# A change to a kernel

A Trainium2 kernel in raw Bass. Each change is traced through the code before it is run; then its result is given, and at the end why.

## The inputs

From the reference program:

~~~python
kernel_name = 'mk_metaformer_d4_conv_nchw256_r4_1cf09a'
~~~

The reference program's inputs, by name, type and shape:

~~~text
x: float32 [16, 64, 16, 16]
L0_conv_conv_up_w: float32 [32, 64, 3, 3]
L0_conv_conv_up_b: float32 [32]
L0_conv_centroids: float32 [32, 64]
L0_conv_upfc_w: float32 [64, 2048]
L0_conv_upfc_b: float32 [64]
L0_conv_t1_w: float32 [64, 128, 1, 1]
L0_conv_t1_b: float32 [64]
L0_conv_t2_w: float32 [64, 64, 1, 1]
L0_conv_t2_b: float32 [64]
L0_ffn_attention_mask: float32 [8, 1, 1, 1024]
L0_ffn_wr: float32 [64, 1]
L0_ffn_br: float32 [1]
L0_ffn_w1: float32 [64, 256]
L0_ffn_b1: float32 [256]
L0_ffn_w2: float32 [256, 64]
L0_ffn_b2: float32 [64]
L1_conv_w1: float32 [32, 64]
L1_conv_w2: float32 [64, 32]
L1_conv_w_enc: float32 [1, 64]
L1_conv_b_enc: float32 [1]
L1_ffn_gate_w: float32 [64, 16]
L1_ffn_gate_b: float32 [16]
L1_ffn_w1: float32 [16, 64, 128]
L1_ffn_w2: float32 [16, 64, 128]
L1_ffn_w3: float32 [16, 128, 64]
L2_conv_wq: float32 [128, 64]
L2_conv_wdw: float32 [64, 1, 3, 3]
L2_conv_wpw: float32 [256, 64]
L2_conv_wout: float32 [64, 128]
L2_conv_bout: float32 [64]
L2_ffn_Wr: float32 [64, 8]
L2_ffn_br: float32 [8]
L2_ffn_ln_g: float32 [8, 64]
L2_ffn_ln_b: float32 [8, 64]
L2_ffn_W1: float32 [8, 64, 256]
L2_ffn_b1: float32 [8, 256]
L2_ffn_W2: float32 [8, 256, 64]
L2_ffn_b2: float32 [8, 64]
L3_conv_w: float32 [64, 64, 3, 3]
L3_ffn_Wr: float32 [64, 8]
L3_ffn_br: float32 [8]
L3_ffn_W1: float32 [8, 64, 128]
L3_ffn_b1: float32 [8, 128]
L3_ffn_W2: float32 [8, 128, 64]
L3_ffn_b2: float32 [8, 64]
L3_ffn_gamma: float32 [64]
L3_ffn_beta: float32 [64]
~~~

## The kernel

This version passes the check below. Parts that the changes do not touch are left out, as marked.

~~~python
from contextlib import ExitStack, contextmanager
import concourse.bass as bass
from concourse import mybir
F32 = mybir.dt.float32
F32R = mybir.dt.float32r
I32 = mybir.dt.int32
ALU = mybir.AluOpType
ACT = mybir.ActivationFunctionType
X_AXIS = mybir.AxisListType.X
P = 128
B, C, H, W = 16, 64, 16, 16
PIX = H * W
TOK = B * PIX
NT = TOK // P
G = 4
TG = NT // G
BG = B // G
QG = BG // 2
CHUNK = 512
NCHUNK = TOK // CHUNK
PADW = W + 2
# ... lines 22 to 27 left out
E3, H3 = 8, 128
HEADS, DH = 8, 16
INNER = HEADS * DH
def build(nc, a, out):
    ctx = ExitStack()
    with ctx:
# ... lines 34 to 75 left out
        ps = ctx.enter_context(nc.psum_tensor("ps", [P, 8, 512], F32))
        ident = sb("ident", [P, P])
# ... lines 78 to 81 left out
        X = sb("X", [P, NT, C])
        XIN = sb("XIN", [P, B // 2, PIX])
        U = sb("U", [P, NT, C])
        Y = XIN[:, :, :].rearrange("p q s -> p (q s)").rearrange("p (t c) -> p t c", c=C)
        tok_tmp = [sb(f"tok_tmp{i}", [P, TG, C]) for i in range(2)]
        tok_split = [sb(f"tok_split{i}", [P, TG, 2, C], F32R) for i in range(2)]
        tokT = sb("tokT", [P, TOK], F32R)
# ... lines 89 to 242 left out
        conv_copy = [sb(f"conv_copy{i}", [P, 2, PIX], region="last") for i in range(2)]
# ... lines 244 to 248 left out
        w1_8 = sb("w1_8", [P, E3, 2, H3], F32R, region="last")
        w2_8 = sb("w2_8", [P, E3, C], region="last")
# ... lines 251 to 254 left out
        im = [sb(f"im{i}", [B, E3], region="last") for i in range(8)]
        i1 = [sb(f"i1_{i}", [B, 1], region="last") for i in range(4)]
# ... lines 257 to 264 left out
        packed = sb("packed", [P, 4], I32, region="last")
        wsel = sb("wsel", [P, 2 * B], region="last")
        b1u = sb("b1u", [P, 2, B], region="last")
        b2u = sb("b2u", [P, B // 2], region="last")
        w1_pick = [sb(f"w1_pick{i}", [P, 2, H3], F32R, region="last") for i in range(8)]
        w2_pick = [sb(f"w2_pick{i}", [P, C], region="last") for i in range(8)]
        gelu_buf = [hid_buf[i // 2][:, (i % 2) * PIX:(i % 2 + 1) * PIX] for i in range(8)]
        sum_copy = [sb(f"sum_copy{i}", [P, PIX], region="last") for i in range(2)]
# ... lines 273 to 300 left out
        def wdma(eng, key, dst, src):
# ... lines 302 to 304 left out
            with nc.allow_non_contiguous_dma(reason="small weights"):
                eng.dma_start(dst, src).then_inc(w_loaded[key][0], 16)
# ... lines 307 to 337 left out
        s_cu, s_t, s_fc = [[sem(f"w_{part}_{step}") for step in ("ps", "copied")] for part in ("cu", "t", "fc")]
# ... lines 339 to 345 left out
        def xt_scalar(act):
            for g in range(G):
                act.wait_ge(s["xt_ps"], g + 1)
                act.activation(X[:, g * TG:(g + 1) * TG, :].rearrange("p t c -> p (t c)"), ps[:, 4 + g, :],
                               ACT.Copy).then_inc(s["xt_done"], 1)
# ... lines 351 to 367 left out
        def w0_scalar(act):
            act.wait_ge(s_cu[0], 1)
            src = ps[0:C, 0, 0:9 * K0].rearrange("p (t k) -> p t k", k=K0)
# ... lines 371 to 380 left out
        def fc_scalar(act):
            act.wait_ge(s_fc[0], 1)
            act.activation(fcT[:, :, :].rearrange("p j c -> p (j c)"), ps[:, 2:4, :].rearrange("p a b -> p (a b)"),
                           ACT.Copy).then_inc(s_fc[1], 1)
# ... lines 385 to 396 left out
        def ln_stats_of(dve, g, x_sem, var_sem, per=1):
            dve.wait_ge(*x_sem(per * (g + 1)))
            ln_stats(dve, g, X[:, g * TG:(g + 1) * TG, :], var_sem)
            dve.wait_ge(*var_sem(g + 1))
        def ln_rstd(pool, g, eps, ready, done):
            t0, t1_ = g * TG, (g + 1) * TG
            pool.wait_ge(*ready(g + 1))
            pool.tensor_tensor(nmean[:, t0:t1_], mean2x[:, t0:t1_], neghalf[:, t0:t1_], ALU.mult)
            plink(pool.tensor_scalar(vpe[:, t0:t1_], var[:, t0:t1_], eps, None, ALU.add))
            plink(pool.tensor_tensor(rstd[:, t0:t1_], vpe[:, t0:t1_], neghalf[:, t0:t1_], ALU.pow))
            pool.tensor_tensor(nmr[:, t0:t1_], nmean[:, t0:t1_], rstd[:, t0:t1_], ALU.mult).then_inc(done.sem, 1)
# ... lines 408 to 418 left out
        def ln_norm(act, g, rstd_sem, u_sem, src=X, dst=None, by_dve=TG // 2):
            act.wait_ge(*rstd_sem(g + 1))
            for t in range(by_dve, TG):
                tt = g * TG + t
                last = act.activation(U[:, tt, :] if dst is None else dst[:, t, :], src[:, tt, :], ACT.Identity,
                                      bias=nmr[:, tt:tt + 1], scale=rstd[:, tt:tt + 1])
            last.then_inc(u_sem.sem, 1)
# ... lines 426 to 448 left out
        def chunk_norm(act, i, rstd_sem, u_sem, src=X, dst=U):
# ... lines 450 to 454 left out
        def chunk_splits(dve, u_sem, fs_sem, ps_sem, groups):
            for g in groups:
# ... lines 457 to 459 left out
                split(dve, tok_split[g % 2], U[:, g * TG:(g + 1) * TG, :], fs_sem)
        def ln_norm_vector(dve, g, rstd_sem, u_sem, src=X, dst=None, by_dve=TG // 2):
            if by_dve:
                dve.wait_ge(*rstd_sem(g + 1))
            for t in range(by_dve):
                tt = g * TG + t
                last = dve.tensor_scalar(U[:, tt, :] if dst is None else dst[:, t, :], src[:, tt, :], rstd[:, tt:tt + 1],
                                         nmr[:, tt:tt + 1], ALU.mult, ALU.add)
            if by_dve:
                vlink(last)
            dve.wait_ge(*u_sem(g + 1))
# ... lines 471 to 481 left out
        def to_padded(act, bank, xp, qi, done, extra_wait=None):
            v = ps[:, bank, :].rearrange("p (h r y x) -> p h r y x", h=2, r=2, x=W)
            for half in range(2):
                dst = xp[:, 2 * qi:2 * qi + 2, :].rearrange("p r (y x) -> p r y x", x=PADW)
# ... lines 486 to 512 left out
        def c0_vector(dve):
# ... lines 514 to 526 left out
            def norm(g):
# ... lines 528 to 531 left out
                ln_center(dve, g, X[:, sl, :], xc[:, :, :]).then_inc(m["c0_xc"].sem, 1)
# ... lines 533 to 558 left out
        def c0_scalar(act):
            act.wait_ge(s["consts"], NCONST)
            wwait(act, "b_cu")
            def padded(g):
# ... lines 563 to 565 left out
                dst = padded_pair[g % 2][:, :, :].rearrange("p q (y x) -> p q y x", x=PADW)
                act.activation(dst[:, :, 1:1 + H, 1:1 + W], ps[:, 1, :].rearrange("p (q y x) -> p q y x", q=2, x=W),
                               ACT.Copy).then_inc(m["c0_xp"].sem, 1)
# ... lines 569 to 580 left out
            def feature(g):
                act.wait_ge(*m["c0_ft_ps"](g + 1))
                act.activation(tokP[:, g * CHUNK:(g + 1) * CHUNK], ps[:, 0, :], ACT.Copy).then_inc(m["c0_ft"].sem, 1)
# ... lines 584 to 592 left out
        def c0_tensor(pe):
# ... lines 594 to 603 left out
            def conv(g):
# ... lines 605 to 608 left out
                for step in range(5):
                    for part in range(2):
# ... lines 611 to 614 left out
                        for q in range(2):
                            for r in range(2):
                                cols = slice((2 * q + part) * K0, (2 * q + part + 1) * K0)
# ... lines 618 to 620 left out
            def logits_t(g):
# ... lines 622 to 626 left out
                for r in range(2):
                    for h in range(2):
                        dst = ps[:, 6, :].rearrange("p (q h r k) -> p h r q k", q=2, h=2, r=2)[:, h, r, :, :]
# ... lines 630 to 657 left out
        def u_vector(dve):
# ... lines 659 to 680 left out
            for two in range(2):
                for i in range(2):
                    ev = e1[half(i)].rearrange("p q (k two) -> p two q k", two=2)[:, two, :, :]
                    iv = ps[half(i), 4, 0:2 * P].rearrange("p (q k two) -> p two q k", two=2, k=K0 // 2)[:, two, :, :]
                    dst = upn2[half(two), :, :].rearrange("p k (q r) -> p r q k", r=2)[:, i, :, :]
# ... lines 686 to 696 left out
            for q in range(2):
                src = ps[half(q), 1, 0:B].rearrange("p (g q r) -> p q g r", q=2, r=2)[:, q, :, :]
# ... lines 699 to 706 left out
        def u_tensor(pe):
# ... lines 708 to 722 left out
            for i in range(2):
                for r in range(2):
                    dst = ps[0:C, 5, 0:B].rearrange("p (a i r) -> p a r i", a=2, r=2)[:, i, r, :]
# ... lines 726 to 737 left out
        def t_tensor(pe):
            def hidden(g):
                if g >= 2:
                    pe.wait_ge(*m["t_h"](g - 1))
                for r in range(2):
                    for q in range(2):
                        last = pe.matmul(ps[half(q), T_HID[g % 2][r], 0:PIX], t1a_t[half(r), :],
                                         tokP[half(r), (2 * g + q) * PIX:(2 * g + q + 1) * PIX], start=True, stop=True)
                last.then_inc(m["t_h_ps"].sem, 1)
            def outp(g):
                pe.wait_ge(*m["t_h"](g + 1))
                if g >= 1:
                    pe.wait_ge(*m["t_o"](g))
                for q in range(2):
                    for r in range(2):
                        last = pe.matmul(ps[half(r), 4 + q, 0:PIX], t2_t[half(q), :], mlp_hid[g % 2][half(q), r, :], start=True, stop=True)
                last.then_inc(m["t_o_ps"].sem, 1)
            def back(g):
                pe.wait_ge(*m["t_o"](g + 1))
                if g >= 2:
                    pe.wait_ge(*m["x1"](g - 1))
                for q in range(2):
                    for h in range(2):
                        last = pe.transpose(ps[:, g % 2, (2 * q + h) * P:(2 * q + h + 1) * P],
                                            mlp_out[g % 2][:, q, h * P:(h + 1) * P], ident[:, :])
                last.then_inc(m["t_b_ps"].sem, 1)
# ... lines 764 to 814 left out
        def ln_pool(pool, eps, var_sem, rstd_sem):
            for g in range(G):
                ln_rstd(pool, g, eps, var_sem, rstd_sem)
        def ln_vector(dve, rstd_sem, u_sem, fs_sem, ps_sem, extra=None, by_dve=TG // 2):
            for g in range(G):
                sl = slice(g * TG, (g + 1) * TG)
                ln_norm_vector(dve, g, rstd_sem, u_sem, by_dve=by_dve)
                if g >= 2:
                    dve.wait_ge(*ps_sem(2 * (g - 1)))
                split(dve, tok_split[g % 2], U[:, sl, :], fs_sem)
# ... lines 825 to 842 left out
        def ln_scalar(act, rstd_sem, u_sem, ps_sem, ft_sem, first_wait=(), sums=None, by_dve=TG // 2):
            ln_norm(act, 0, rstd_sem, u_sem, by_dve=by_dve)
            for g in range(G):
                if g + 1 < G:
                    ln_norm(act, g + 1, rstd_sem, u_sem, by_dve=by_dve)
# ... lines 848 to 850 left out
                for j in (2 * g, 2 * g + 1):
                    act.wait_ge(*ps_sem(j + 1))
                    if sums is None:
                        act.activation(tokT[:, j * CHUNK:(j + 1) * CHUNK], ps[:, j % 2, :], ACT.Copy).then_inc(ft_sem.sem, 1)
                        continue
                    for r in range(2):
                        src, dst = [x.rearrange("p (h r s) -> p r h s", h=2, r=2)[:, r, :, :]
# ... lines 858 to 860 left out
        def f_pool(pool):
            ln_pool(pool, 1e-5, m["f_var"], m["f_rstd"])
            for g in range(G):
                sl = slice(g * TG, (g + 1) * TG)
                pool.wait_ge(*m["f_fs"](g + 1))
                pool.tensor_tensor(X[:, sl, :], X[:, sl, :], U[:, sl, :], ALU.add).then_inc(m["f_u"].sem, 1)
        YB = (6, 5, 6, 5)
        def f_vector(dve):
# ... lines 869 to 876 left out
            dve.scalar_tensor_tensor(tk[:, 0:PIX], tk[:, 0:PIX], -2.9e38, wl[:, :], ALU.is_le, ALU.mult).then_inc(m["f_mask"].sem, 1)
# ... lines 878 to 882 left out
            for g in range(G):
# ... lines 884 to 889 left out
                dve.tensor_tensor(X[:, sl, :], X[:, sl, :], Y[:, sl, :], ALU.add).then_inc(m["x2"].sem, 1)
# ... lines 891 to 903 left out
        def f_scalar(act):
# ... lines 905 to 907 left out
            def gelu(j):
                for hc in range(2):
                    act.wait_ge(*m["f_h_ps"](2 * j + hc + 1))
                    if j >= 4:
                        act.wait_ge(*m["f_y_ps"](j // 2 - 1))
                    act.activation(ffn_hid[j % 4][:, hc, :], ps[:, HID0[j % 2] + hc, :], ACT.Gelu_apprx_tanh,
                                   bias=b_f1[:, hc:hc + 1]).then_inc(m["f_h"].sem, 1)
            def move(g):
                act.wait_ge(*m["f_y_ps"](g + 1))
                if g >= 2:
                    act.wait_ge(*m["f_yt_ps"](g - 1))
                act.activation(ffn_outT[g % 2][:, :], ps[:, 4, :], ACT.Identity, bias=b_f2[:, :]).then_inc(m["f_y"].sem, 1)
# ... lines 920 to 929 left out
        def f_tensor(pe):
            def logits(g):
                if g == 0:
                    pe.wait_ge(s_wr, 1)
                for b in range(BG * g, BG * (g + 1)):
                    j, r = b // 2, b % 2
                    cols = tokT[:, j * CHUNK:(j + 1) * CHUNK].rearrange("p (h r s) -> p r h s", h=2, r=2)[:, r, :, :]
# ... lines 937 to 945 left out
            def hidden(j):
                for hc in range(2):
                    if j >= 2:
                        pe.wait_ge(*m["f_h"](2 * (j - 2) + hc + 1))
                    for part in range(2):
                        last = pe.matmul(ps[:, HID0[j % 2] + hc, :], f1[:, part, hc * P:(hc + 1) * P],
                                         tokT[:, j * CHUNK:(j + 1) * CHUNK], start=(part == 0), stop=(part == 1))
                    last.then_inc(m["f_h_ps"].sem, 1)
            def outp(g):
                pe.wait_ge(*m["f_h"](4 * g + 4))
                if g >= 1:
                    pe.wait_ge(*m["f_y"](g))
                for hc in range(2):
                    for jj in range(2):
                        last = pe.matmul(ps[jj * C:(jj + 1) * C, 4, :], f2[:, hc, :], ffn_hid[(2 * g + jj) % 4][:, hc, :],
                                         start=(hc == 0), stop=(hc == 1))
                last.then_inc(m["f_y_ps"].sem, 1)
            def back(g):
                pe.wait_ge(*m["f_y"](g + 1))
                if g >= 2:
                    pe.wait_ge(*m["f_yb"](g - 1))
                for t in range(4):
                    dst = ps[:, YB[g], :].rearrange("p (j t c) -> p t j c", j=2, c=C)[:, t, :, :]
                    last = pe.matmul(dst, ffn_outT[g % 2][:, t * P:(t + 1) * P], ident[:, :], is_transpose=True)
                last.then_inc(m["f_yt_ps"].sem, 1)
# ... lines 971 to 1013 left out
        def v_vector(dve):
# ... lines 1015 to 1038 left out
            for g in range(G):
# ... lines 1040 to 1046 left out
                dve.tensor_tensor(X[:, sl, :], X[:, sl, :], xc, ALU.add).then_inc(m["x3"].sem, 1)
# ... lines 1048 to 1050 left out
        def v_scalar(act):
# ... lines 1052 to 1055 left out
            act.activation(ba[0][:, :, :].rearrange("p b k -> p (b k)"), ps[0:C, 1, 0:C], ACT.Sigmoid,
                           bias=b_enc[:, :]).then_inc(m["v_a"].sem, 1)
# ... lines 1058 to 1108 left out
        def router_logits(dve, mm, rts, half, ne, bias, bank, rescale=None):
# ... lines 1110 to 1155 left out
        def router_move(act, mm, half, bank):
            act.wait_ge(*mm["dt_ps"](half + 1))
            act.activation(disp_rows[:, half * 2 * P:(half + 1) * 2 * P], ps[:, bank, 0:2 * P], ACT.Copy).then_inc(mm["dt"].sem, 1)
        def router_store(sp, mm, ne, chunks, half, stored):
# ... lines 1160 to 1166 left out
            sp.wait_ge(stored, 16 * (chunks[-1] + 1))
        def router_load(sp, mm, ne, i, landed):
            pairs = ne // 4
            dram = disp_dram[0 if ne == E1 else 1]
            for k in range(2):
                if i >= 1:
                    sp.wait_ge(*mm["w"](2 + (i - 1) * 2 * pairs + (k + 1) * pairs))
                for r in range(2):
                    src = dram[i, r * 2 * pairs + k * pairs:r * 2 * pairs + (k + 1) * pairs, :]
                    sp.dma_start(disp_all[r * C:(r + 1) * C, k, 0:pairs, :],
                                 src.unsqueeze(0).to_broadcast([C, pairs, CHUNK])).then_inc(landed[k], 16)
# ... lines 1178 to 1224 left out
        def e1_weights_scalar(act, step):
# ... lines 1226 to 1228 left out
            act.activation(w12[:, 0, k, 4 * i:4 * i + 4, :], w12_raw[:, k, 4 * i:4 * i + 4, :], ACT.Copy).then_inc(s_w12h, 1)
# ... lines 1230 to 1254 left out
                              ALU.add).then_inc(mm["ta"].sem, 1)
# ... lines 1256 to 1314 left out
        def prep_scalar(act, e):
# ... lines 1316 to 1321 left out
            else:
                act.activation(w1_6[:, 0, f, :], w1_raw[:, f, :], ACT.Copy, scale=lng[:, f:f + 1]).then_inc(prep["hi"].sem, 1)
        E1_BY_DVE = (0, 0, 0, TG // 2)
        def e1_front(dve, g):
# ... lines 1326 to 1328 left out
            split(dve, tok_split[g % 2], U[:, g * TG:(g + 1) * TG, :], e1["fs"])
        def e1_vector(dve):
# ... lines 1331 to 1335 left out
            dve.sem_inc(mm["ta"].sem, 1)
# ... lines 1337 to 1351 left out
            def chunk(i, prev):
                for e in range(E1):
                    gate(i, e)
                    if prev is not None:
# ... lines 1356 to 1361 left out
                        for step in STEPS_AT.get(e, ()):
                            chunk_stats(dve, prev, X, m["d_var"], step)
                    if e % 4 == 3:
                        for p in (e // 2 - 3, e // 2 - 2):
                            if p >= 0:
                                weigh(i, p)
                            elif prev is not None:
                                weigh(prev, PAIRS1 + p)
                    if prev is None:
# ... lines 1371 to 1379 left out
            for step in range(STEPS):
                chunk_stats(dve, NCHUNK - 1, X, m["d_var"], step)
        def e1_scalar(act):
            mm = e1
            for g in range(G + 1):
                if g < G:
                    ln_norm(act, g, mm["rstd"], mm["xu"], by_dve=E1_BY_DVE[g])
                if g >= 1:
                    for j in (2 * g - 2, 2 * g - 1):
                        act.wait_ge(*mm["ft_ps"](j + 1))
                        act.activation(tokT[:, j * CHUNK:(j + 1) * CHUNK], ps[:, j % 2, :], ACT.Copy).then_inc(mm["ft"].sem, 1)
# ... lines 1391 to 1393 left out
            def chunk(i, prev, second=False):
                for e in range(E1):
# ... lines 1396 to 1398 left out
                    if prev is None:
                        prep_scalar(act, e)
                    if prev is None and e == 1:
# ... lines 1402 to 1404 left out
                    if e == 15 and prev is not None:
# ... lines 1406 to 1408 left out
            with act.Fori(2, NCHUNK) as i:
                chunk(i, i - 1)
            chunk_norm(act, NCHUNK - 1, m["d_rstd"], m["d_u"])
        def e1_tensor(pe):
# ... lines 1413 to 1421 left out
            def hidden(i, e):
                for k in range(2):
                    pe.wait_ge(*mm[("act", "m1")[k]](i * E1 + (e + 1)))
                    for part in range(2):
                        last = pe.matmul(ps[:, 2 * k + e % 2, :], w12[:, part, k, EXPERT1[e], :], tokT[:, bass.ts(i, CHUNK)],
                                         start=(part == 0), stop=(part == 1))
                    last.then_inc(mm[("h_ps", "h2_ps")[k]].sem, 1)
            pe.wait_ge(s_w12, 8)
            hidden(0, 0)
            hidden(0, 1)
# ... lines 1432 to 1435 left out
            def outp(i, q):
                pe.wait_ge(*mm["m1"](i * E1 + (4 * q + 6)))
                for p in (2 * q, 2 * q + 1):
                    pe.wait_ge(*mm["w"](i * PAIRS1 + (p + 1)))
                    for f in range(2):
                        e = 2 * p + f
                        last = pe.matmul(ps[f * C:(f + 1) * C, 4 + p % 2, :], w3[:, EXPERT1[e], :], hid_buf[e % 8][:, :],
                                         start=True, stop=True)
                    last.then_inc(mm["o_ps"].sem, 1)
            def chunk(i, prev):
                for e in range(E1):
                    if prev is not None or e >= 2:
                        hidden(i, e)
                    if e == 2 and prev == 0:
                        router_transpose(pe, mm, route1, 1, (5, 6))
                    if e == 6 and prev is not None:
                        back(prev)
                    if e % 4 == 3:
                        if e >= 7:
                            outp(i, e // 4 - 1)
                        elif prev is not None:
                            outp(prev, E1 // 4 - 1)
            def back(i):
                pe.wait_ge(*mm["acc"](1 + (i + 1) * (PAIRS1 - 1)))
                pe.wait_ge(*mm["ta"](i + 1))
                for t in range(4):
                    last = pe.transpose(ps[:, 7, t * P:(t + 1) * P], out_acc[:, t * P:(t + 1) * P], ident[:, :])
                last.then_inc(mm["t_ps"].sem, 1)
# ... lines 1464 to 1466 left out
            outp(NCHUNK - 1, E1 // 4 - 1)
            back(NCHUNK - 1)
# ... lines 1469 to 1473 left out
        def d_sync(sp):
# ... lines 1475 to 1479 left out
            wdma(sp, "datt", b_o[:, :], a["L2_conv_bout"].unsqueeze(0).to_broadcast([P, C]))
# ... lines 1481 to 1525 left out
        def d_vector(dve):
# ... lines 1527 to 1570 left out
            for g in range(G):
# ... lines 1572 to 1574 left out
                dve.tensor_tensor(X[:, sl, :], X[:, sl, :], ps[:, 4 + g % 2, :].rearrange("p (t c) -> p t c", c=C),
# ... lines 1576 to 1580 left out
        def e2_front(dve, g):
            ln_norm_vector(dve, g, e2["rstd"], e2["xu"])
            if g >= 2:
                dve.wait_ge(*e2["ft_ps"](2 * (g - 1)))
            split(dve, tok_split[g % 2], U[:, g * TG:(g + 1) * TG, :], e2["fs"])
        def d_scalar(act):
            def padded(g):
                if g >= 2:
                    act.wait_ge(*m["d_cv_ps"](2 * (g - 1)))
                for j in range(2):
                    act.wait_ge(*m["d_ft_ps"](2 * g + j + 1))
                    act.activation(tokT[:, (2 * g + j) * CHUNK:(2 * g + j + 1) * CHUNK], ps[:, j, :], ACT.Copy)
# ... lines 1593 to 1599 left out
            def q_move(g):
                for j in range(2):
                    act.wait_ge(*m["d_qt_ps"](2 * g + j + 1))
                    act.activation(q_T[:, (2 * g + j) * CHUNK:(2 * g + j + 1) * CHUNK], ps[:, j, :], ACT.Copy).then_inc(m["d_qt"].sem, 1)
            def kd(j):
# ... lines 1605 to 1607 left out
                act.activation(kv_in[j % 2][:, :], ps[:, 4, :], ACT.Copy).then_inc(m["d_kd"].sem, 1)
            def kexp(j):
# ... lines 1610 to 1612 left out
                act.activation(v_tok[j % 2][:, :, :].rearrange("p t c -> p (t c)"), ps[:, 6, :], ACT.Copy).then_inc(m["d_v"].sem, 1)
                act.wait_ge(*m["d_km"](j + 1))
                for r in range(2):
                    b = 2 * j + r
                    last = act.activation(k_exp[j % 2][:, r * PIX:(r + 1) * PIX], ps[:, 5, r * PIX:(r + 1) * PIX], ACT.Exp,
                                          bias=nkm[:, b:b + 1], accum_out=ksum[:, b:b + 1])
                last.then_inc(m["d_ke"].sem, 1)
            def kt(j):
                act.wait_ge(*m["d_kt_ps"](j + 1))
                act.activation(k_tok[j % 2][:, :, :].rearrange("p t c -> p (t c)"), ps[:, 7, :], ACT.Copy).then_inc(m["d_kt"].sem, 1)
# ... lines 1623 to 1638 left out
            for j in range(NCHUNK):
# ... lines 1640 to 1642 left out
                act.activation(k_exp[j % 2][:, :], ps[:, 2 + j % 2, :], ACT.Gelu).then_inc(m["d_g"].sem, 1)
                if j % 2 == 1 and j >= 5:
                    ln_norm(act, j // 2 - 2, e2["rstd"], e2["xu"])
        def d_tensor(pe):
# ... lines 1647 to 1653 left out
            def qlog(g):
                for j in range(2):
# ... lines 1656 to 1658 left out
                    for t in range(4):
                        lhs = tokT[:, (2 * g + j) * CHUNK + t * P:(2 * g + j) * CHUNK + (t + 1) * P]
                        for part in range(2):
                            last = pe.matmul(ps[:, 2 + j, t * P:(t + 1) * P], lhs, wq[:, part, :], start=(part == 0), stop=(part == 1))
# ... lines 1663 to 1724 left out
            def att(j):
# ... lines 1726 to 1729 left out
                for r in range(2):
                    b = 2 * j + r
                    image = lambda cols: cols.rearrange("p (h r s) -> p r h s", h=2, r=2)[:, r, :, :]
                    last = pe.matmul(image(ps[:, 2 + j % 2, :]), CTX[:, b, :], image(q_T[:, j * CHUNK:(j + 1) * CHUNK]),
# ... lines 1734 to 1757 left out
        def e2_sync(sp):
# ... lines 1759 to 1761 left out
            wdma(sp, "e2s", b_gw_6[:, :], a["L2_ffn_br"].unsqueeze(0).to_broadcast([P, E2]))
# ... lines 1763 to 1778 left out
        def e2_pool(pool):
            wwait(pool, "datt")
            for g in range(G):
                sl = slice(g * TG, (g + 1) * TG)
                pool.wait_ge(*m["d_u"](2 * g + 2))
                pool.tensor_tensor(X[:, sl, :], X[:, sl, :], bcm(b_o[:, :], TG), ALU.add).then_inc(m["d_xo"].sem, 1)
# ... lines 1785 to 1794 left out
            def between(i, p):
                if i == 0 and p == 1:
                    pool.wait_ge(*m["q_i8hi"](1))
                    pool.tensor_tensor(w1_8[:, :, 1, :], w1_8raw[:, :, :], w1_8[:, :, 0, :].bitcast(F32), ALU.subtract).then_inc(m["q_i8lo"].sem, 1)
# ... lines 1799 to 1826 left out
        def e2_vector(dve):
            mm = e2
            dve.sem_inc(mm["w"].sem, 2)
            dve.sem_inc(mm["ta"].sem, 1)
# ... lines 1831 to 1836 left out
            dve.tensor_tensor(b1_6[:, :], b1_t[:, :], ps[:, 6, 0:2 * E2], ALU.add).then_inc(prep["bias"].sem, 1)
# ... lines 1838 to 1845 left out
            def chunk(i, prev):
                for p in range(PAIRS2):
                    if prev is None:
# ... lines 1849 to 1852 left out
                    elif prev is not None:
                        weigh(prev, PAIRS2 - 1)
                    if prev is None:
                        continue
                    if p == 1:
                        experts_finish(dve, mm, prev)
                        for step in range(STEPS):
                            chunk_stats(dve, prev, X, m["q_var"], step)
# ... lines 1861 to 1865 left out
            for step in range(STEPS):
                chunk_stats(dve, NCHUNK - 1, X, m["q_var"], step)
        def e2_scalar(act):
            mm = e2
            for g in range(G):
                for j in (2 * g, 2 * g + 1):
                    act.wait_ge(*mm["ft_ps"](j + 1))
                    act.activation(tokT[:, j * CHUNK:(j + 1) * CHUNK], ps[:, j % 2, :], ACT.Copy).then_inc(mm["ft"].sem, 1)
                if g + 2 < G:
                    ln_norm(act, g + 2, mm["rstd"], mm["xu"])
            act.wait_ge(*prep["bias"](1))
            act.sem_inc(mm["act"].sem, 4)
            router_scalar(act, mm, route2, 0)
            def chunk(i, prev):
                for u in range(U2):
# ... lines 1881 to 1883 left out
                    act.activation(hid_buf[u % 8][:, :], ps[:, u % 4, :], ACT.Gelu, bias=b1_6[:, unit:unit + 1]).then_inc(mm["act"].sem, 1)
                    if u == 7 and prev is None:
                        router_move(act, mm, 0, 6)
                    if u == 12 and prev is None:
                        wwait(act, "i8")
                        act.activation(w1_8[:, :, 0, :], w1_8raw[:, :, :], ACT.Copy).then_inc(m["q_i8hi"].sem, 1)
                    if u == 15 and prev is not None:
                        chunk_norm(act, prev, m["q_rstd"], m["q_u"])
            chunk(0, None)
            with act.Fori(1, NCHUNK) as i:
                chunk(i, i - 1)
            chunk_norm(act, NCHUNK - 1, m["q_rstd"], m["q_u"])
        def e2_tensor(pe):
            mm = e2
            ln_tensor(pe, mm["fs"], mm["ft_ps"], mm["ft"], then=lambda g: router_tensor(pe, g, gw2_6, E2, 7, mm["lg_ps"]), fill=bias_tensor)
            def hidden(i, u):
                e, h = EXPERT2[u], u % 2
                pe.wait_ge(*mm["act"](i * U2 + (u + 1)))
                for part in range(2):
                    last = pe.matmul(ps[:, u % 4, :], w1_6[:, part, e, h * P:(h + 1) * P], tokT[:, bass.ts(i, CHUNK)],
                                     start=(part == 0), stop=(part == 1))
                last.then_inc(mm["h_ps"].sem, 1)
# ... lines 1906 to 1908 left out
            def outp(i, p):
                pe.wait_ge(*mm["act"](i * U2 + (4 * p + 8)))
                pe.wait_ge(*mm["w"](i * PAIRS2 + (p + 1)))
                for h in range(2):
                    for r in range(2):
                        u = 4 * p + 2 * r + h
                        last = pe.matmul(ps[r * C:(r + 1) * C, 4 + p % 2, :], w2_6[:, EXPERT2[u], h, :], hid_buf[u % 8][:, :],
                                         start=(h == 0), stop=(h == 1))
                last.then_inc(mm["o_ps"].sem, 1)
            def chunk(i, prev):
                for p in range(PAIRS2):
                    for u in range(4 * p, 4 * p + 4):
                        hidden(i, u)
                    if p == 1 and prev is None:
# ... lines 1923 to 1925 left out
                    if p >= 1:
                        outp(i, p - 1)
                    elif prev is not None:
                        outp(prev, PAIRS2 - 1)
                    if p >= 2 and prev is None:
                        taps_tensor(pe, (9, 15)[p - 2])
                    if p == 1 and prev is not None:
                        back(prev)
            def back(i):
                pe.wait_ge(*mm["acc"](1 + (i + 1) * (PAIRS2 - 1)))
                pe.wait_ge(*mm["ta"](i + 1))
                for t in range(4):
                    last = pe.transpose(ps[:, 7, t * P:(t + 1) * P], out_acc[:, t * P:(t + 1) * P], ident[:, :])
                last.then_inc(mm["t_ps"].sem, 1)
# ... lines 1940 to 1942 left out
            outp(NCHUNK - 1, PAIRS2 - 1)
            back(NCHUNK - 1)
# ... lines 1945 to 1950 left out
        def q_vector(dve):
            for g in range(G):
                xs = X[:, g * TG:(g + 1) * TG, :]
# ... lines 1954 to 1956 left out
        def q_scalar(act):
            def padded(g):
# ... lines 1959 to 1961 left out
                dst = padded_pair[g % 2][:, :, :].rearrange("p q (y x) -> p q y x", x=PADW)
                act.activation(dst[:, :, 1:1 + H, 1:1 + W], ps[:, g % 2, :].rearrange("p (q y x) -> p q y x", q=2, x=W),
                               ACT.Copy).then_inc(m["q_xp"].sem, 1)
            def move(g):
                act.wait_ge(*m["q_cv_ps"](g + 1))
                if g >= 2:
                    act.wait_ge(*m["q_t_ps"](g - 1))
                for r in range(2):
                    last = act.activation(conv_copy[g % 2][:, r, :], ps[:, 2 + 2 * (g % 2) + r, 0:PIX], ACT.Copy)
                last.then_inc(m["q_cv"].sem, 1)
            act.wait_ge(*m["q_edge"](2))
            padded(0)
            for g in range(G):
                if g + 1 < G:
                    padded(g + 1)
                move(g)
        def q_tensor(pe):
            pe.wait_ge(*m["q_w"](1))
            def tr(g):
# ... lines 1981 to 1985 left out
                for i in range(4):
                    t = g * TG + 2 * i
                    last = pe.transpose(ps[:, g % 2, i * P:(i + 1) * P], U[:, t:t + 2, :].rearrange("p t c -> p (t c)"), ident[:, :])
                last.then_inc(m["q_ft_ps"].sem, 1)
            def conv(g):
# ... lines 1991 to 1996 left out
                for t in range(9):
                    dy, dx = t // 3, t % 3
                    for r in range(2):
                        for q in range(2):
                            rows, cols = slice(r * C, (r + 1) * C), slice(q * C, (q + 1) * C)
                            last = pe.matmul(ps[cols, 2 + 2 * (g % 2) + r, 0:PIX], cw_t[rows, t, :],
                                             xp[rows, q, dy:dy + H, dx:dx + W], start=(t == 0), stop=(t == 8))
                last.then_inc(m["q_cv_ps"].sem, 1)
            def back(g):
                pe.wait_ge(*m["q_cv"](g + 1))
                if g >= 2:
                    pe.wait_ge(*m["x7"](g - 1))
                for r in range(2):
                    for h in range(2):
                        dst = ps[:, 6 + g % 2, :].rearrange("p (q h r c) -> p h r q c", q=2, h=2, r=2)[:, h, r, :, :]
                        last = pe.matmul(dst, conv_copy[g % 2][:, r, h * P:(h + 1) * P], ident[:, :], is_transpose=True)
                last.then_inc(m["q_t_ps"].sem, 1)
            tr(0)
            for g in range(G):
                if g + 1 < G:
                    tr(g + 1)
                conv(g)
                if g:
                    back(g - 1)
            back(G - 1)
        retire(e2)
# ... lines 2023 to 2029 stand in the diff
            sp.wait_ge(*m["x5"](G))
            for h in range(2):
                wdma(sp, "i8", wr_8[h * C:(h + 1) * C, :], a["L3_ffn_Wr"])
            wdma(sp, "i8", br_8[:, :], a["L3_ffn_br"].unsqueeze(0).to_broadcast([B, E3]))
            wdma(sp, "i8", gam[:, :], a["L3_ffn_gamma"].unsqueeze(0).to_broadcast([P, C]))
            wdma(sp, "i8", bet[:, :], a["L3_ffn_beta"].unsqueeze(0).to_broadcast([P, C]))
            for h in range(2):
                wdma(sp, "i8", w1_8raw[h * C:(h + 1) * C, :, :], a["L3_ffn_W1"].rearrange("e d f -> d e f"))
            wdma(sp, "i8", w2_8[:, :, :], a["L3_ffn_W2"].rearrange("e f o -> f e o"))
            wdma(sp, "i8", b1_8[:, :], a["L3_ffn_b1"])
            wdma(sp, "i8", b2_8[:, :], a["L3_ffn_b2"])
        def i_pool(pool):
            ln_pool(pool, 1e-5, m["i_var"], m["i_rstd"])
            wwait(pool, "i8")
            for g in range(G):
# ... lines 2045 to 2051 stand in the diff
            ln_vector(dve, m["i_rstd"], m["i_u"], m["i_fs"], m["i_ft_ps"])
            dve.wait_ge(*m["i_ft"](NCHUNK))
            dve.tensor_scalar(mean8[:, :], tsum[:, :], 1.0 / PIX, None, ALU.mult).then_inc(m["i_mean"].sem, 1)
            dve.wait_ge(*m["i_lg_ps"](1))
            vlink(dve.tensor_tensor(im[0][:, :], ps[0:B, 3, 0:E3], br_8[:, :], ALU.add))
            vlink(dve.tensor_reduce(i1[0][:, :], im[0][:, :], X_AXIS, ALU.max))
            dve.tensor_scalar(im[1][:, :], im[0][:, :], i1[0][:, :], None, ALU.subtract).then_inc(m["i_l"].sem, 1)
            dve.wait_ge(*m["i_e"](1))
            vlink(dve.tensor_reduce(i1[0][:, :], im[2][:, :], X_AXIS, ALU.add))
# ... lines 2061 to 2063 left out
            vlink(dve.tensor_scalar(im[4][:, :], ps[0:B, 3, 0:E3], float(PIX), None, ALU.mult))
# ... lines 2065 to 2073 left out
            rv = rev[0:B, 0:E3]
# ... lines 2075 to 2094 left out
            tp = ps[0:E3, 2, :]
            dve.tensor_copy(hotT[:, :, :].rearrange("p k b -> p (k b)"), tp[:, 0:2 * B])
            dve.tensor_copy(dwT[:, :], tp[:, 2 * B:3 * B])
            pairs = ps[:, 2, P:P + 4 * B].rearrange("p (n v) -> p n v", v=2)
            vlink(dve.tensor_tensor(placed[:, :].rearrange("p (a n) -> p a n", n=8), pairs[:, :, 0].rearrange("p (a n) -> p a n", n=8),
                                    bcm(pow8[:, :], 4), ALU.mult))
            vlink(dve.tensor_reduce(packed_f[:, :], placed[:, :].rearrange("p (a n) -> p a n", n=8), X_AXIS, ALU.add))
            vlink(dve.tensor_copy(packed[:, :], packed_f[:, :]))
            dve.tensor_copy(wsel[:, :], pairs[:, :, 1]).then_inc(m["i_tr"].sem, 1)
            dve.wait_ge(*m["i_bc_ps"](1))
            dve.tensor_copy(b1u[:, :, :].rearrange("p k b -> p (k b)"), ps[:, 3, 0:2 * B])
            dve.tensor_copy(b2u[:, :], ps[:, 3, 2 * B:2 * B + B // 2]).then_inc(m["i_ready"].sem, 1)
# ... lines 2107 to 2149 stand in the diff
            act.activation(im[2][:, :], im[1][:, :], ACT.Exp).then_inc(m["i_e"].sem, 1)
            act.wait_ge(*m["i_l2"](1))
            act.activation(im[2][:, :], im[1][:, :], ACT.Exp).then_inc(m["i_e2"].sem, 1)
            act.wait_ge(*m["i_w"](1))
            act.activation(i1[1][:, :], i1[0][:, :], ACT.Exp).then_inc(m["i_we"].sem, 1)
# ... lines 2155 to 2183 stand in the diff
            pe.wait_ge(*m["i_mean"](1))
            wwait(pe, "i8")
            pe.matmul(ps[0:B, 3, 0:E3], mean8[:, :], wr_8[:, :], start=True, stop=True).then_inc(m["i_lg_ps"].sem, 1)
            pe.wait_ge(*m["i_rw"](1))
            pe.matmul(ps[0:B, 3, 0:E3], ones[0:B, 0:B], im[3][:, :], start=True, stop=True).then_inc(m["i_ld_ps"].sem, 1)
            pe.wait_ge(*m["i_top"](1))
            for k in range(2):
                pe.transpose(ps[0:E3, 2, k * B:(k + 1) * B], hot[:, k, :], ident[0:B, 0:B])
            pe.transpose(ps[0:E3, 2, 2 * B:3 * B], im[7][:, :], ident[0:B, 0:B])
            pe.matmul(ps[:, 2, P:P + 4 * B], ones[0:B, :], dia[:, :, :, :].rearrange("p b k v -> p (b k v)"), start=True,
                      stop=True).then_inc(m["i_tr_ps"].sem, 1)
            pe.wait_ge(*m["i_tr"](1))
            pe.matmul(ps[:, 3, 0:2 * B], b1_8[:, :], hotT[:, :, :].rearrange("p k b -> p (k b)"), start=True, stop=True)
            dv = dwT[:, :].rearrange("p (q r) -> p r q", r=2)
            for r in range(2):
                last = pe.matmul(ps[r * C:(r + 1) * C, 3, 2 * B:2 * B + B // 2], b2_8[:, :], dv[:, r, :], start=True, stop=True)
            last.then_inc(m["i_bc_ps"].sem, 1)
            pe.wait_ge(*m["i_ready"](1))
# ... lines 2202 to 2243 stand in the diff
                pe.wait_ge(*m["x8"](g + 1))
                if g >= 2:
                    pe.wait_ge(s_oc, g - 1)
                for i in range(4):
                    t = g * TG + 2 * i
                    last = pe.transpose(ps[:, g % 2, i * P:(i + 1) * P], X[:, t:t + 2, :].rearrange("p t c -> p (t c)"), ident[:, :])
                last.then_inc(s_ot, 1)
        OUTB = XIN
        def o_scalar(act):
            for g in range(G):
                act.wait_ge(s_ot, g + 1)
                act.activation(OUTB[:, 2 * g:2 * g + 2, :].rearrange("p q s -> p (q s)"), ps[:, g % 2, :], ACT.Copy).then_inc(s_oc, 1)
        def o_sync(sp):
            ov = out.rearrange("(q r) c h w -> (r c) q (h w)", r=2)
            for g in range(G):
                sp.wait_ge(s_oc, g + 1)
                sp.dma_start(ov[:, 2 * g:2 * g + 2, :], OUTB[:, 2 * g:2 * g + 2, :]).then_inc(s_out, 16)
            sp.wait_ge(s_out, 16 * G)
        block = ctx.enter_context(nc.Block())
        @block.sync
        def _(sp):
            load_sync(sp)
            f_sync(sp)
# ... lines 2267 to 2346 left out
~~~

## The check

Each version is built for the chip and then run in the instruction-level simulator with its race detector on. The run must end, and the outputs must be finite and agree with the reference within bounds. A version can fail by a data race, a semaphore race, a deadlock, NaN or inf, wrong values, a read of memory that it has not written, or a refusal by the build. The simulator fills memory that was never written with NaN and refuses most reads of bytes that still belong to an earlier tile.

## Change 1, to the kernel above

~~~diff
--- before.py
+++ after.py
@@ -2023,7 +2023,7 @@
         NU = 2 * B
         sig8 = signals((G, "i_var i_rstd i_fs i_u i_xb z_var z_rstd z_u x8"), (NCHUNK, "i_ft_ps i_ft"),
                        (1, "i_mean i_lg_ps i_l i_e i_rw i_ld_ps i_l2 i_e2 i_w i_we i_top i_tr_ps i_tr i_bc_ps i_ready"),
-                       (4 + NU, "i_h"), (8 + NU, "i_y_ps"), (NU, "i_h_ps i_ws"), (2 + NCHUNK, "i_yc i_t_ps i_z"))
+                       (4 + NU, "i_h"), (8 + NU, "i_y_ps"), (NU, "i_h_ps i_ws i_ws2"), (2 + NCHUNK, "i_yc i_t_ps i_z"))
         m.update(sig8)
         CAP = -(-TOK * 5 // 4 // E3)
         def i_sync(sp):
@@ -2045,7 +2045,22 @@
                 sl = slice(g * TG, (g + 1) * TG)
                 pool.wait_ge(*m["i_fs"](g + 1))
                 pool.tensor_tensor(X[:, sl, :], X[:, sl, :], bcm(bet[:, :], TG), ALU.add).then_inc(m["i_xb"].sem, 1)
-            ln_pool(pool, 1e-5, m["z_var"], m["z_rstd"])
+            pool.wait_ge(*m["i_tr"](1))
+            def picks(i):
+                ids = pool.value_load(packed[0:1, i // 2:i // 2 + 1], min_val=0, max_val=E3 ** 8 - 1)
+                for n in range(4 * (i % 2), 4 * (i % 2) + 4):
+                    e = pool.snap((ids >> (3 * n)) & (E3 - 1), min_val=0, max_val=E3 - 1)
+                    pool.wait_ge(*m["i_y_ps"](4 * i + 4))
+                    u = 4 * i + n % 4
+                    pool.tensor_tensor(w2_pick[n][:, :], w2_8[:, bass.ds(e, 1), :].rearrange("p e c -> p (e c)"),
+                                       wsel[:, u:u + 1].to_broadcast([P, C]), ALU.mult).then_inc(m["i_ws2"].sem, 1)
+            for i in range(NCHUNK):
+                picks(i)
+                if i in (5, 7):
+                    ln_rstd(pool, (i - 5) // 2, 1e-5, m["z_var"], m["z_rstd"])
+            for g in (2, 3):
+                ln_rstd(pool, g, 1e-5, m["z_var"], m["z_rstd"])
+        Z_BY_DVE = (0, 2, TG // 2, TG // 2)
         HB, SUM, BACK = (2, 3, 4, 5), (6, 1), (7, 0)
         def i_vector(dve):
             wwait(dve, "i8")
@@ -2107,43 +2122,39 @@
             dve.wait_ge(*m["i_ready"](1))
             dve.sem_inc(m["i_z"].sem, 2)
             dve.wait_ge(*m["q_i8lo"](1))
-            def finish(two, p):
-                i = two * 2 + p
-                dve.wait_ge(*m["i_t_ps"](two * 2 + (p + 3)))
-                us_ = U[:, bass.ts(i, 4), :]
-                dve.tensor_tensor(us_, us_, ps[:, BACK[p], 0:4 * C].rearrange("p (t c) -> p t c", c=C), ALU.add).then_inc(m["i_z"].sem, 1)
-            def pick(two, n, ids):
-                e = dve.snap((ids >> (3 * n)) & (E3 - 1), min_val=0, max_val=E3 - 1)
-                dve.wait_ge(*m["i_y_ps"](two * 8 + (n // 4 * 4 + 4)))
-                dve.tensor_copy(w1_pick[n][:, :, :], w1_8[:, bass.ds(e, 1), :, :].rearrange("p e h f -> p (e h) f"))
-                dve.tensor_scalar(w2_pick[n][:, :], w2_8[:, bass.ds(e, 1), :].rearrange("p e c -> p (e c)"),
-                                  wsel[:, bass.ds(two * 8 + n, 1)], None, ALU.mult).then_inc(m["i_ws"].sem, 1)
-            def chunks(two, prev):
-                ids = dve.value_load(packed[0:1, bass.ds(two, 1)], min_val=0, max_val=E3 ** 8 - 1)
-                for n in range(8):
-                    pick(two, n, ids)
-                    if n in (5, 7) and prev is not None:
-                        finish(prev, (n - 5) // 2)
-            chunks(0, None)
-            with dve.Fori(1, NCHUNK // 2) as two:
-                chunks(two, two - 1)
-            for p in range(2):
-                finish(NCHUNK // 2 - 1, p)
-            dve.wait_ge(*m["i_z"](NCHUNK + 2))
+            def finish(i):
+                dve.wait_ge(*m["i_t_ps"](i + 3))
+                us_ = U[:, 4 * i:4 * i + 4, :]
+                dve.tensor_tensor(us_, us_, ps[:, BACK[i % 2], 0:4 * C].rearrange("p (t c) -> p t c", c=C), ALU.add).then_inc(m["i_z"].sem, 1)
+            def picks(i):
+                ids = dve.value_load(packed[0:1, i // 2:i // 2 + 1], min_val=0, max_val=E3 ** 8 - 1)
+                for n in range(4 * (i % 2), 4 * (i % 2) + 4):
+                    e = dve.snap((ids >> (3 * n)) & (E3 - 1), min_val=0, max_val=E3 - 1)
+                    if i >= 2:
+                        dve.wait_ge(*m["i_h_ps"](4 * (i - 2) + n % 4 + 1))
+                    dve.tensor_copy(w1_pick[n][:, :, :], w1_8[:, bass.ds(e, 1), :, :].rearrange("p e h f -> p (e h) f")).then_inc(m["i_ws"].sem, 1)
             def zstats(g):
+                dve.wait_ge(*m["i_z"](2 + 2 * g + 2))
                 ln_stats(dve, g, U[:, g * TG:(g + 1) * TG, :], m["z_var"])
-                dve.wait_ge(*m["z_var"](g + 1))
-            zstats(0)
-            zstats(1)
-            for g in range(G):
+            def zout(g):
                 sl = slice(g * TG, (g + 1) * TG)
                 xc = tok_tmp[g % 2][:, :, :]
-                if g + 2 < G:
-                    zstats(g + 2)
-                ln_norm_vector(dve, g, m["z_rstd"], m["z_u"], src=U, dst=tok_tmp[g % 2], by_dve=2)
+                ln_norm_vector(dve, g, m["z_rstd"], m["z_u"], src=U, dst=tok_tmp[g % 2], by_dve=Z_BY_DVE[g])
                 vlink(dve.tensor_tensor(xc, xc, bcm(gam[:, :], TG), ALU.mult))
                 dve.wait_ge(*m["i_xb"](g + 1))
                 dve.tensor_tensor(X[:, sl, :], X[:, sl, :], xc, ALU.add).then_inc(m["x8"].sem, 1)
+            picks(0)
+            picks(1)
+            for i in range(2, NCHUNK + 2):
+                if i < NCHUNK:
+                    picks(i)
+                if i == NCHUNK:
+                    zout(0)
+                finish(i - 2)
+                if i % 2 == 1:
+                    zstats(i // 2 - 1)
+            for g in range(1, G):
+                zout(g)
         def i_scalar(act):
             ln_scalar(act, m["i_rstd"], m["i_u"], m["i_ft_ps"], m["i_ft"], sums=tsum)
             act.wait_ge(*m["i_l"](1))
@@ -2155,29 +2166,31 @@
             act.wait_ge(*m["i_ready"](1))
             act.sem_inc(m["i_yc"].sem, 2)
             act.sem_inc(m["i_h"].sem, 4)
-            def gelu(two, p):
+            def gelu(i):
                 for n in range(4):
-                    u = 4 * p + n
-                    act.wait_ge(*m["i_h_ps"](two * 8 + (u + 1)))
-                    act.wait_ge(*m["i_y_ps"](two * 8 + (4 * p + 4)))
-                    act.activation(gelu_buf[u], ps[:, HB[n], 0:PIX], ACT.Gelu,
-                                   bias=b1u[:, n % 2, bass.ds(two * 4 + (2 * p + n // 2), 1)]).then_inc(m["i_h"].sem, 1)
-            def move(two, p):
-                act.wait_ge(*m["i_y_ps"](two * 8 + (4 * p + 12)))
-                act.wait_ge(*m["i_t_ps"](two * 2 + (p + 1)))
-                act.activation(sum_copy[p][:, :], ps[:, SUM[p], 0:PIX], ACT.Identity,
-                               bias=b2u[:, bass.ds(two * 2 + p, 1)]).then_inc(m["i_yc"].sem, 1)
-            def chunks(two, prev):
-                for p in range(2):
-                    gelu(two, p)
-                    move(two, p)
-            chunks(0, None)
-            with act.Fori(1, NCHUNK // 2) as two:
-                chunks(two, None)
-            for g in range(G):
+                    b = 2 * i + n // 2
+                    act.wait_ge(*m["i_h_ps"](4 * i + n + 1))
+                    act.wait_ge(*m["i_y_ps"](4 * i + 4))
+                    act.activation(gelu_buf[4 * (i % 2) + n], ps[:, HB[n], 0:PIX], ACT.Gelu,
+                                   bias=b1u[:, n % 2, b:b + 1]).then_inc(m["i_h"].sem, 1)
+            def move(i):
+                act.wait_ge(*m["i_y_ps"](4 * i + 12))
+                act.wait_ge(*m["i_t_ps"](i + 1))
+                act.activation(sum_copy[i % 2][:, :], ps[:, SUM[i % 2], 0:PIX], ACT.Identity,
+                               bias=b2u[:, i:i + 1]).then_inc(m["i_yc"].sem, 1)
+            def znorm(g):
                 if g >= 2:
                     act.wait_ge(*m["x8"](g - 1))
-                ln_norm(act, g, m["z_rstd"], m["z_u"], src=U, dst=tok_tmp[g % 2], by_dve=2)
+                ln_norm(act, g, m["z_rstd"], m["z_u"], src=U, dst=tok_tmp[g % 2], by_dve=Z_BY_DVE[g])
+            gelu(0)
+            for i in range(1, NCHUNK + 1):
+                if i < NCHUNK:
+                    gelu(i)
+                move(i - 1)
+                if i == NCHUNK - 1:
+                    znorm(0)
+            for g in range(1, G):
+                znorm(g)
         def i_tensor(pe):
             pe.wait_ge(*m["x7"](G))
             ln_tensor(pe, m["i_fs"], m["i_ft_ps"], m["i_ft"])
@@ -2202,42 +2215,38 @@
             pe.wait_ge(*m["i_ft"](NCHUNK))
             pe.sem_inc(m["i_y_ps"].sem, 8)
             pe.sem_inc(m["i_t_ps"].sem, 2)
-            def hidden(two, p):
-                cols = tokT[:, bass.ts(two * 2 + p, CHUNK)].rearrange("p (h r s) -> p r h s", h=2, r=2)
+            def hidden(i):
+                cols = tokT[:, i * CHUNK:(i + 1) * CHUNK].rearrange("p (h r s) -> p r h s", h=2, r=2)
                 for n in range(4):
-                    u = 4 * p + n
-                    pe.wait_ge(*m["i_ws"](two * 8 + (u + 1)))
-                    pe.wait_ge(*m["i_h"](two * 8 + (u + 1)))
+                    pe.wait_ge(*m["i_ws"](4 * i + n + 1))
+                    pe.wait_ge(*m["i_h"](4 * i + n + 1))
                     for part in range(2):
-                        last = pe.matmul(ps[:, HB[n], 0:PIX], w1_pick[u][:, part, :], cols[:, n // 2, :, :],
+                        last = pe.matmul(ps[:, HB[n], 0:PIX], w1_pick[4 * (i % 2) + n][:, part, :], cols[:, n // 2, :, :],
                                          start=(part == 0), stop=(part == 1))
                     last.then_inc(m["i_h_ps"].sem, 1)
-            def outp(two, p):
-                pe.wait_ge(*m["i_yc"](two * 2 + (p + 1)))
-                pe.wait_ge(*m["i_h"](two * 8 + (4 * p + 8)))
+            def outp(i):
+                pe.wait_ge(*m["i_ws2"](4 * i + 4))
+                pe.wait_ge(*m["i_yc"](i + 1))
+                pe.wait_ge(*m["i_h"](4 * i + 8))
                 for k in range(2):
                     for r in range(2):
-                        u = 4 * p + 2 * r + k
-                        pe.matmul(ps[r * C:(r + 1) * C, SUM[p], 0:PIX], w2_pick[u][:, :], gelu_buf[u], start=(k == 0),
+                        u = 4 * (i % 2) + 2 * r + k
+                        pe.matmul(ps[r * C:(r + 1) * C, SUM[i % 2], 0:PIX], w2_pick[u][:, :], gelu_buf[u], start=(k == 0),
                                   stop=(k == 1)).then_inc(m["i_y_ps"].sem, 1)
-            def back(two, p):
-                pe.wait_ge(*m["i_yc"](two * 2 + (p + 3)))
-                pe.wait_ge(*m["i_z"](two * 2 + (p + 1)))
+            def back(i):
+                pe.wait_ge(*m["i_yc"](i + 3))
+                pe.wait_ge(*m["i_z"](i + 1))
                 for h in range(2):
-                    last = pe.transpose(ps[:, BACK[p], h * P:(h + 1) * P], sum_copy[p][:, h * P:(h + 1) * P], ident[:, :])
+                    last = pe.transpose(ps[:, BACK[i % 2], h * P:(h + 1) * P], sum_copy[i % 2][:, h * P:(h + 1) * P], ident[:, :])
                 last.then_inc(m["i_t_ps"].sem, 1)
-            def chunks(two, prev):
-                for p in range(2):
-                    hidden(two, p)
-                    if prev is not None:
-                        back(prev, p)
-                    outp(two, p)
-            chunks(0, None)
-            with pe.Fori(1, NCHUNK // 2) as two:
-                chunks(two, two - 1)
-            last_two = NCHUNK // 2 - 1
-            back(last_two, 0)
-            back(last_two, 1)
+            hidden(0)
+            for i in range(NCHUNK):
+                if i + 1 < NCHUNK:
+                    hidden(i + 1)
+                outp(i)
+                if i >= 1:
+                    back(i - 1)
+            back(NCHUNK - 1)
         s_ot = sem("o_ps"); s_oc = sem("o_copied"); s_out = sem("o_stored")
         def o_tensor(pe):
             for g in range(G):
~~~

### Trace

1. Hunks in order.
   - `signals`: adds `i_ws2`, total NU = 32.
   - `i_pool`: `ln_pool` for z is replaced by `picks(i)`, which writes `w2_pick` from `w2_8`, `wsel` and `packed`, with four `ln_rstd` calls interleaved. `Z_BY_DVE` = (0, 2, 4, 4) is new.
   - `i_vector`: rolled loops are unrolled. `picks` now writes only `w1_pick`. `finish` reads banks BACK = (7, 0) into U. `zstats(g)` waits on `i_z`. `zout(0)` moves ahead of `finish(6)`.
   - `i_scalar`: `gelu`, `move` and `znorm` are unrolled, with `znorm(0)` placed before `move(7)`.
   - `i_tensor`: `hidden` now runs one chunk ahead; `outp` gains a wait on `i_ws2`; `back(i-1)` comes after `outp(i)`.
   - `o_tensor` is unchanged; it uses banks 0 and 1 after `x8`.

2. Constants: TOK = 4096, NT = 32, TG = 8, NCHUNK = 8. In the pool `picks`, are `packed` and `wsel` ready? `packed` is written under `vlink`, then the `wsel` copy increments `i_tr`, and the pool does `pool.wait_ge(*m["i_tr"](1))`. `w2_8` is covered by `wwait(pool, "i8")`. All operands of the new `tensor_tensor` are in SBUF, so GpSimd touches no PSUM. These reads are ordered.

3. Reuse of `w2_pick`: `picks(i)` waits for `i_y_ps` at 4i+4. The initial 8 plus four per `outp` gives 8+4(i-2)+4 = 4i+4 after `outp(i-2)`. For i = 0 and 1 the values 4 and 8 are met by the `sem_inc` of 8; for i = 7 it is 32, after `outp(5)`. The slot `4*(i%2)+n` is therefore free. The consumer waits `i_ws2(4 * i + 4)`, ending at 32, which equals the total.

4. Reuse of `w1_pick`: DVE waits `i_h_ps` at 4(i-2)+n%4+1, the completion of that unit in `hidden(i-2)`. For i = 2 the values are 1..4, for i = 7 they are 21..24. `hidden(i)` reads after `i_ws(4i+n+1)`. Early overwriting is excluded.

5. Hidden banks 2..5: `hidden(i)` waits `i_h` at 4i+n+1. With 4 initial, that is gelu (i-1, n). With `hidden(1)` ahead of `outp(0)`, bank HB[n] is still emptied first. `gelu(i)` waits `i_y_ps(4i+4)`, so `gelu_buf[4*(i%2)+n]` has been consumed by `outp(i-2)`.

6. Sum banks 6 and 1: `outp(i)` waits `i_yc(i+1)`, meaning `move(i-2)` has finished (2 initial + i-1). `move(i)` waits `i_y_ps(4i+12)`, its own `outp`, and `i_t_ps(i+1)`, so `back(i-2)` has left `sum_copy[i%2]`. `back(i)` waits `i_yc(i+3)`, its own move. Values for i = 7: 8, 40, 8 and 10, within the declared totals.

7. Back banks: `back(i)` waits `i_z(i+1)`, which is `finish(i-2)`. `finish(i)` waits `i_t_ps(i+3)`, which is `back(i)`. Inside the phase both directions are held.

8. Could the new order deadlock? PE runs h0 h1 o0 h2 o1 b0 h3 o2 b1 ... h7 o6 b5 o7 b6 b7. DVE runs picks 0, 1, 2, finish 0, picks 3, finish 1, zstats 0, and so on. `back(1)` needs `hidden(3)`, and `picks(3)` precedes `finish(1)`, so it is supplied. Pool reaches `ln_rstd(0)` after picks 5; it needs `z_var(1)` from zstats 0, which needs only `finish(1)`. `ln_rstd(1)` after picks 7 needs zstats 1, issued at DVE trip 5. `znorm(0)` runs after `move(6)`, and `z_rstd(1)` has already come without it. `zout(0)` waits on `z_u(1)`, needing `move(6)`, which needs `outp(6)` and `back(4)`; neither needs `finish(6)`. `back(7)` needs `i_z(8)`, which is `finish(5)`, issued at trip 7. No cycle appears.

9. Layer norm split: with `Z_BY_DVE[0]` = 0, the vector side skips its rstd wait, writes nothing, and waits `z_u(1)`; ACT writes all eight tiles of `tok_tmp[0]`. For the other groups both sides use the same table. `znorm(2)` waits `x8(1)` and `znorm(3)` waits `x8(2)`, protecting `tok_tmp`. The scratch inside `ln_stats` is left out, so nothing is concluded from it.

10. Who else relied on `x8` coming after every `finish`? The final `o_tensor` does `pe.wait_ge(*m["x8"](g + 1))`, then `pe.transpose(ps[:, g % 2, ...`. For g = 0 it waits for x8 ≥ 1 and writes bank 0, columns 0..511. The g = 0 trip has no `s_oc` wait.

11. Bank 0 is also `BACK[1]`. `back(7)` writes `ps[:, BACK[1], 0:256]`, and `finish(7)` reads `ps[:, BACK[i % 2], 0:4 * C]`, also bank 0, columns 0..255. Before the change, DVE issued both last finishes and `dve.wait_ge(*m["i_z"](NCHUNK + 2))` before any `x8` increment. That order, both finishes ahead of every `x8` increment, kept bank 0 safe.

12. Now DVE at i = 8 runs `zout(0)`, which increments `x8` to 1, then `finish(6)`; at i = 9 it runs `finish(7)`. PE runs `back(7)` and then the output transpose for g = 0. x8 ≥ 1 says nothing of `finish(7)`. `back(7)` waits only for `i_yc(10)` and `i_z(8)`, that is, through `finish(5)`. Nothing in the printed lines orders the PE write of bank 0 after the DVE read by `finish(7)`. The block's call list is left out, but the printed `o_tensor` body carries only these waits.

13. Does timing hide it? `finish(7)` can start only when `back(7)` raises `i_t_ps` to 10, while PE's next transposes target the same bank as soon as x8 ≥ 1. If `zout(0)` is early, PE proceeds immediately and overlaps the read. If it is late, PE wakes on `x8` while DVE still has `finish(6)` and then `finish(7)` to run. Either way the transpose contends with or precedes the read. The Trainium skill's PSUM page says that a TensorE write and a VectorE read of one bank and quadrant at the same time collide, and that accesses must be guarded by bank and quadrant with semaphores.

14. Bank 1, for g = 1: its last reader is `move(7)`, and `back(7)` waits `i_yc(10)`, so PE is ordered after it. The new fault is confined to bank 0.

15. Weighing: the pick, gelu, sum and back rings close by count, and no deadlock was found. The bank 0 hazard exists on every schedule because the ordering edge through `x8(1)` has gone. A wrong value could follow from the same overwrite, but the race detector should meet the unordered pair first. The forecast is a data race between the first output transpose and `finish(7)`.

Verdict before the run: it fails with a data race (chance of passing: 4 in 100).

### Result

The version failed with a data race.

~~~text
PsumBankConflict: PSUM bank conflict (core 0): PE WRITE(ps) and the earlier DVE READ(ps) both use PSUM bank 0, partitions 0-31, and nothing orders them: the earlier instruction is DVE instruction #1290 and engine PE is only synchronized with DVE instructions through #1288.
Prior Instruction I-5451 : DVE TensorTensor wait:S[ta]>=19 out=[dt.float32@U_56_set+1792:[[2048, 128], [1, 256]]] in=[dt.float32@U_56_set+1792:[[2048, 128], [1, 256]], dt.float32@ps_set:[[4096, 128], [1, 256]]] op=AluOpType.add  update:S[i_z]++1
Current Instruction I-8974 :  PE Matmult wait:S[d_kt]>=9 out=[dt.float32@ps_set:[[4096, 128], [1, 128]]] in=[dt.float32@ident_49_set:[[128, 128], [1, 128]], dt.float32@X_54_set:[[2048, 128], [1, 128]]] start_tensor_calc=True stop_tensor_calc=True is_transpose=True tile_size=(128, 128) tile_position=(0, 0) 
~~~

## Trying a fix

Steps 10 to 12 found this. DVE #1290, I-5451, is `finish(7)`: U offset 1792 is 7*256, and it reads `ps_set` bank 0. PE I-8974 is the first output transpose, ordered only through #1288. PE needs `i_z` at `NCHUNK + 2` before writing bank 0.

~~~diff
--- before.py
+++ after.py
@@ -2250,4 +2250,5 @@
         s_ot = sem("o_ps"); s_oc = sem("o_copied"); s_out = sem("o_stored")
         def o_tensor(pe):
+            pe.wait_ge(*m["i_z"](NCHUNK + 2))
             for g in range(G):
                 pe.wait_ge(*m["x8"](g + 1))
~~~

`i_z` starts with 2 and gains one per `finish`, so 10 arrives with `finish(7)`, within the declared total. That finish needs `back(7)`, which PE issues earlier, and nothing before it needs an output transpose, so no cycle forms. Bank 1 is already ordered by `i_yc(10)`. The remaining risk is a hidden race in left-out scratch of `ln_stats`, or a later group of the interleaved norm; both look unlikely. Chance of passing: 92 in 100.

The patched version passed the check.

The pass confirms that `i_z` at `NCHUNK + 2` orders the first output transpose after `finish(7)`, and that no further fault stops the check; the patched version was not run on a chip. The patch cures the fault. It gives up the overlap of the g = 0 output transpose with `finish(6)`; overlap with `finish(7)` was the fault itself. Issuing `zout(0)` after `finish(7)` would also order it, but gives up that part of the change. "which PE issues earlier" rests on the left-out call list.

## Why change 1 failed

The Trainium skill's PSUM page gives the deciding rule: accesses by two engines to one bank and quadrant need ordering. Before change 1, both last finishes stood ahead of every `x8` increment, so that signal also vouched for them. By that page an overlap on a chip raises `PSUM_COLLISION` and can corrupt the read; a transpose that finishes first overwrites the sums. Neither was run on a chip.

The trace in hindsight. Steps 10 to 12 decided it, and they hold.

Step 1 is false in "four `ln_rstd` calls interleaved": two stand inside the pick loop, after i = 5 and 7, and two follow it. Nothing later rests on this, and step 8 places the first two correctly. The counts in step 6, 8, 40, 8 and 10, hold on recounting.

Step 13's "Either way the transpose contends with or precedes the read" is a timing guess; the result shows a missing order, not the timing. Step 9 left the `ln_stats` scratch open, and step 12 left the call list unseen. The pass of the patched version raises no simulator objection to the scratch or to the counts in steps 2 to 8.

To carry over. When a phase's first output signal is moved ahead of its last PSUM reads, check each later consumer of that signal for banks those reads still use. A removed order may have been the only guard.
